# Feed-forward phase: run-time loops over batch chunks replaced by fully unrolled Python loops, with register counts and the helper semaphore removed

A Trainium2 kernel in raw Bass, reviewed for correctness before it was run.

## The reference

~~~python
import numpy as np
import jax
import jax.numpy as jnp
def _softmax(x, axis=-1):
    return jax.nn.softmax(x, axis=axis)
def _gelu(x):
    return jax.nn.gelu(x, approximate=True)
def _silu(x):
    return jax.nn.silu(x)
def _sigmoid(x):
    return jax.nn.sigmoid(x)
def _layernorm(x, axis=-1, eps=1e-05):
    m = jnp.mean(x, axis=axis, keepdims=True)
    v = jnp.var(x, axis=axis, keepdims=True)
    return (x - m) / jnp.sqrt(v + eps)
def _scatter_add(tgt, idx, src, axis=0):
    return tgt.at[idx].add(src)
def _segment_sum(src, seg, n):
    return jax.ops.segment_sum(src, seg, n)
kernel_name = 'mk_flamingo_gated_d1_seqx_r4_4a680b'
def setup_inputs(seed: int=0):
    np.random.seed(seed)
    _w = jnp.asarray
    def _rec_inputs():
        import jax
        import jax.numpy as jnp
        _rk = jax.random.key(seed)
        x = 7.22e-05 + 1 * jax.random.normal(jax.random.fold_in(_rk, 1), (16, 256, 256), jnp.float32)
        _lenS = 256 - jax.random.randint(jax.random.fold_in(_rk, 7), (16,), 0, max(1, 256 // 4) + 1, jnp.int32)
        _lenS2 = 256 - jax.random.randint(jax.random.fold_in(_rk, 8), (16,), 0, max(1, 256 // 4) + 1, jnp.int32)
        _ctx_1024P = jax.random.normal(jax.random.fold_in(_rk, 11), (16, 16, 256), jnp.float32)
        _ctx_1024c = jax.random.dirichlet(jax.random.fold_in(_rk, 511), 0.3 * jnp.ones((16,), jnp.float32), (16, 256))
        _ctx_1024t = jnp.einsum('bsk,bkd->bsd', _ctx_1024c, _ctx_1024P)
        _ctx_1024t = _ctx_1024t * jax.lax.rsqrt(jnp.mean(jnp.square(_ctx_1024t)) + 1e-12) * 0.953939
        ctx_1024 = 4.13588e-05 + 0.999923 * (_ctx_1024t + 0.3 * jax.random.normal(jax.random.fold_in(_rk, 611), (16, 256, 256), jnp.float32))
        _g = jax.random.normal(jax.random.fold_in(_rk, 9001), (2, 1), jnp.float32)
        _g = jnp.sign(_g) * jnp.maximum(jnp.abs(_g), 1.0) + (_g == 0) * 1.0
        g_xattn = _g[0]
        g_ffn = _g[1]
        return (x, ctx_1024, g_xattn, g_ffn)
    x, ctx_1024, g_xattn, g_ffn = _rec_inputs()
    def _L0_xattn_setup():
        import jax, jax.numpy as jnp
        import numpy as np
        EMBED_DIM = 256
        NUM_HEADS = 16
        HEAD_DIM = EMBED_DIM // NUM_HEADS
        key = jax.random.key(seed)
        ks = jax.random.split(key, 11)
        B, S, D = (4, 512, EMBED_DIM)
        scale = 1.0 / np.sqrt(D)
        inp = {'Q': jax.random.normal(ks[0], (B, S, D), jnp.float32), 'K': jax.random.normal(ks[1], (B, S, D), jnp.float32), 'V': jax.random.normal(ks[2], (B, S, D), jnp.float32), 'Wq': jax.random.normal(ks[3], (D, D), jnp.float32) * scale, 'bq': jax.random.normal(ks[4], (D,), jnp.float32) * 0.01, 'Wk': jax.random.normal(ks[5], (D, D), jnp.float32) * scale, 'bk': jax.random.normal(ks[6], (D,), jnp.float32) * 0.01, 'Wv': jax.random.normal(ks[7], (D, D), jnp.float32) * scale, 'bv': jax.random.normal(ks[8], (D,), jnp.float32) * 0.01, 'Wo': jax.random.normal(ks[9], (D, D), jnp.float32) * scale, 'bo': jax.random.normal(ks[10], (D,), jnp.float32) * 0.01}
        return inp
    _L0_xattn_all = _L0_xattn_setup()
    _L0_xattn_in = {k: v for k, v in _L0_xattn_all.items() if k in ('Wq', 'bq', 'Wk', 'bk', 'Wv', 'bv', 'Wo', 'bo')}
    del _L0_xattn_all
    def _L0_ffn_setup():
        import jax, jax.numpy as jnp
        import numpy as np
        BLOCK = 32
        W_BITS = 4
        ACT_BITS = 16
        def act_qdq(x):
            qmax = 2.0 ** (ACT_BITS - 1) - 1.0
            scale = jnp.maximum(jnp.max(jnp.abs(x)) / qmax, 1e-12)
            return jnp.clip(jnp.round(x / scale), -qmax - 1.0, qmax) * scale
        def fixed_qdq_u16(x):
            scale = 1.0 / 65536.0
            return jnp.clip(jnp.round(x / scale), 0.0, 65535.0) * scale
        def lpbq_dequant(w):
            O, I = w.shape
            qmax = 2.0 ** (W_BITS - 1) - 1.0
            wb = w.reshape(O, I // BLOCK, BLOCK)
            s = jnp.maximum(jnp.max(jnp.abs(wb), axis=-1, keepdims=True) / qmax, 1e-12)
            wq = jnp.clip(jnp.round(wb / s), -qmax - 1.0, qmax) * s
            return wq.reshape(O, I)
        key = jax.random.key(seed)
        k1, k2, k3, k4 = jax.random.split(key, 4)
        B, S, H, I = (2, 1024, 256, 768)
        x = jax.random.normal(k1, (B, S, H), jnp.float32)
        w_gate = jax.random.normal(k2, (I, H), jnp.float32) * 0.02
        w_up = jax.random.normal(k3, (I, H), jnp.float32) * 0.02
        w_down = jax.random.normal(k4, (H, I), jnp.float32) * 0.02
        return {'x': x, 'w_gate': w_gate, 'w_up': w_up, 'w_down': w_down}
    _L0_ffn_all = _L0_ffn_setup()
    _L0_ffn_in = {k: v for k, v in _L0_ffn_all.items() if k in ('w_gate', 'w_up', 'w_down')}
    del _L0_ffn_all
    return {'x': x, 'ctx_1024': ctx_1024, 'g_xattn': g_xattn, 'g_ffn': g_ffn, 'L0_xattn_Wq': _L0_xattn_in['Wq'], 'L0_xattn_bq': _L0_xattn_in['bq'], 'L0_xattn_Wk': _L0_xattn_in['Wk'], 'L0_xattn_bk': _L0_xattn_in['bk'], 'L0_xattn_Wv': _L0_xattn_in['Wv'], 'L0_xattn_bv': _L0_xattn_in['bv'], 'L0_xattn_Wo': _L0_xattn_in['Wo'], 'L0_xattn_bo': _L0_xattn_in['bo'], 'L0_ffn_w_gate': _L0_ffn_in['w_gate'], 'L0_ffn_w_up': _L0_ffn_in['w_up'], 'L0_ffn_w_down': _L0_ffn_in['w_down']}
def reference(x, ctx_1024, g_xattn, g_ffn, L0_xattn_Wq, L0_xattn_bq, L0_xattn_Wk, L0_xattn_bk, L0_xattn_Wv, L0_xattn_bv, L0_xattn_Wo, L0_xattn_bo, L0_ffn_w_gate, L0_ffn_w_up, L0_ffn_w_down):
    import jax
    import jax.numpy as jnp
    def _L0_xattn_ref(Q, K, V, Wq, bq, Wk, bk, Wv, bv, Wo, bo):
        import jax, jax.numpy as jnp
        import numpy as np
        EMBED_DIM = 256
        NUM_HEADS = 16
        HEAD_DIM = EMBED_DIM // NUM_HEADS
        B, S, D = Q.shape
        H, Hd = (NUM_HEADS, HEAD_DIM)
        q = Q @ Wq.T + bq
        k = K @ Wk.T + bk
        v = V @ Wv.T + bv
        q = q.reshape(B, S, H, Hd).transpose(0, 2, 1, 3)
        k = k.reshape(B, S, H, Hd).transpose(0, 2, 1, 3)
        v = v.reshape(B, S, H, Hd).transpose(0, 2, 1, 3)
        scores = jnp.einsum('bhqd,bhkd->bhqk', q, k) / jnp.sqrt(jnp.float32(Hd))
        attn = jax.nn.softmax(scores, axis=-1)
        out = jnp.einsum('bhqk,bhkd->bhqd', attn, v)
        out = out.transpose(0, 2, 1, 3).reshape(B, S, D)
        return out @ Wo.T + bo
    def _L0_ffn_ref(x, w_gate, w_up, w_down):
        import jax, jax.numpy as jnp
        import numpy as np
        BLOCK = 32
        W_BITS = 4
        ACT_BITS = 16
        def act_qdq(x):
            qmax = 2.0 ** (ACT_BITS - 1) - 1.0
            scale = jnp.maximum(jnp.max(jnp.abs(x)) / qmax, 1e-12)
            return jnp.clip(jnp.round(x / scale), -qmax - 1.0, qmax) * scale
        def fixed_qdq_u16(x):
            scale = 1.0 / 65536.0
            return jnp.clip(jnp.round(x / scale), 0.0, 65535.0) * scale
        def lpbq_dequant(w):
            O, I = w.shape
            qmax = 2.0 ** (W_BITS - 1) - 1.0
            wb = w.reshape(O, I // BLOCK, BLOCK)
            s = jnp.maximum(jnp.max(jnp.abs(wb), axis=-1, keepdims=True) / qmax, 1e-12)
            wq = jnp.clip(jnp.round(wb / s), -qmax - 1.0, qmax) * s
            return wq.reshape(O, I)
        x = act_qdq(x)
        up = act_qdq(x @ lpbq_dequant(w_up).T)
        gate = act_qdq(x @ lpbq_dequant(w_gate).T)
        sig = fixed_qdq_u16(jax.nn.sigmoid(gate))
        gate = act_qdq(gate * sig)
        o = act_qdq(gate * up)
        return o @ lpbq_dequant(w_down).T
    x = x + jnp.tanh(g_xattn[0]) * _L0_xattn_ref(_layernorm(x, axis=-1), ctx_1024, ctx_1024, L0_xattn_Wq, L0_xattn_bq, L0_xattn_Wk, L0_xattn_bk, L0_xattn_Wv, L0_xattn_bv, L0_xattn_Wo, L0_xattn_bo)
    x = x + jnp.tanh(g_ffn[0]) * _L0_ffn_ref(_layernorm(x, axis=-1), L0_ffn_w_gate, L0_ffn_w_up, L0_ffn_w_down)
    return x
_drawn_inputs = setup_inputs
def setup_inputs(seed=0):
    import zlib
    import numpy as np
    out = dict(_drawn_inputs(seed))
    spreads = {}
    factors = {'L0_xattn_bq': 35.621, 'L0_xattn_bk': 64.0, 'L0_xattn_bv': 8.0, 'L0_xattn_bo': 7.816}
    for name, (base, spread) in spreads.items():
        noise = np.random.default_rng([zlib.crc32(name.encode()), seed]).standard_normal(out[name].shape)
        drawn = base * np.exp(spread * noise) if base else spread * noise
        out[name] = jnp.asarray(drawn.astype(out[name].dtype))
    for name, factor in factors.items():
        out[name] = (out[name] * factor).astype(out[name].dtype)
    return out
~~~

## The kernel before

This version passed the check below.

Parts that the change does not touch are left out, as marked.

~~~python
from contextlib import ExitStack
import concourse.bass as bass
from concourse import mybir
ALU = mybir.AluOpType
ACT = mybir.ActivationFunctionType
AX = mybir.AxisListType
F32 = mybir.dt.float32
F16 = mybir.dt.float16
I16 = mybir.dt.int16
U16 = mybir.dt.uint16
RMAX = bass.bass_isa.ReduceOp.absmax
P = 128
EPS = 1e-5
WS = 16.0
FS = 256.0
MS = 64.0
HD = 16
NH = 16
PAIRS = NH // 2
QMAX = 32767.0
BLOCK = 32
LEVELS = 65536.0
def attention(nc, t, x, ctx, out):
    NB, S, D = x.shape
    KT = S // P
    UNITS = PAIRS * KT
    SPAN = range(-3, NB + 2)
    FIRST = 3
    LAST = FIRST + 3 * ((NB - 4 - FIRST) // 3) - 1
# ... lines 30 to 32 left out
    qk_dram = nc.dram_tensor("qk_dram", (3, 4, 2, HD, 4 * KT * S), F16, kind="Internal").ap()
    rec_dram = nc.dram_tensor("rec_dram", (3, 4, 4 * S), F32, kind="Internal").ap()
    with ExitStack() as es:
        def sb(name, shape, dt):
            return es.enter_context(nc.sbuf_tensor(name, shape, dt))
        def pb(name, shape, dt):
            return es.enter_context(nc.psum_tensor(name, shape, dt))
        def sem(name):
            return es.enter_context(nc.semaphore(name))
# ... lines 42 to 94 left out
        F = t["w_gate"].shape[0]
        NW = F * D // P
        NBLK = NW // BLOCK
# ... lines 98 to 191 left out
        def count(n):
            return max(n, 0) if isinstance(n, int) else n
        def held(eng, n):
            if isinstance(n, int):
                return max(n, 0)
            eng.reg_mov(counts[eng.engine], n)
            eng.wait_ge(ident_set, 1)
            return counts[eng.engine]
        def upto(it, k):
# ... lines 201 to 203 left out
        def first(it, at):
            return isinstance(it, int) and it == at
        def iterations(eng, body):
            for it in SPAN:
                if it < FIRST:
# ... lines 209 to 217 left out
        def _(sp):
# ... lines 219 to 235 left out
            def load_weights(i):
                name, cols = (("w_gate", D), ("w_up", D), ("w_down", F))[i]
                sp.dma_start(wn[i].rearrange("p (f d) -> p f d", d=cols),
                             t[name].rearrange("(f p) d -> p f d", p=P)).then_inc(wn_loaded, 16)
            def body(it, b):
                n = (b + 2) % 3
                if first(it, NB - 4):
# ... lines 243 to 259 left out
                if has(it, -2):
                    sp.wait_ge(y_done, held(sp, upto(it, -2)))
                    sp.dma_start(ov[it - 2], y[:]).then_inc(y_stored, 16)
                if has(it, 0):
                    sp.wait_ge(mh_done, held(sp, 2 * it + 2))
# ... lines 265 to 315 left out
        def _(pe):
            def split_product(o, lh, ll, rh, rl, last):
                terms = [(l, r, k) for l, r in ((lh, rh), (lh, rl), (ll, rh)) for k in range(last)]
                for n, (l, r, k) in enumerate(terms):
# ... lines 320 to 332 left out
            def turn_max(bank, b, hf):
                for tt in range(KT):
                    mm = nc.tensor.transpose(bank[0:8, 0, tt * P:(tt + 1) * P],
                                             negm[:, b, tt, 8 * hf:8 * hf + 8], ident[:])
                mm.then_inc(mt_done, 1)
            def turn_weights(k):
                i, part, half_ = k // 4, k % 4 // 2, k % 2
                pe.wait_ge(w_high, i + 1)
                pe.wait_ge(w_low, i + 1)
                pe.wait_ge(w_kept, max(k - 1, 0))
                bank = s_ps[k % 2][:].rearrange("p a b -> p (a b)").bitcast(F16)
                for f in range(6):
                    if i < 2:
                        at0 = f * D + half_ * P
                    else:
                        at0 = f % 2 * F + (3 * half_ + f // 2) * P
                    mm = nc.tensor.transpose(bank[:, f * P:(f + 1) * P], wq[:, i % 2, part, at0:at0 + P], t["ident16"][:])
                mm.then_inc(w_turned, 1)
            def values(bat, b, u):
# ... lines 352 to 354 left out
                for kt in range(KT):
                    for c in range(4):
                        mm = nc.tensor.matmul(pv_ps[32 * c:32 * c + 32, u % 2, :],
                                              vt[:, b, kt, 8 * (c // 2) + 2 * u + c % 2, :],
                                              pt[:, u % 2, c // 2, kt, c % 2, :],
                                              start=kt == 0, stop=kt == KT - 1)
                mm.then_inc(pv_done, 1)
            pe.wait_ge(ident_set, 2)
            def body(it, b):
                for j in range(PAIRS):
                    bank = misc[j % 2]
# ... lines 366 to 381 left out
                    if first(it, -2) and j == 5:
# ... lines 383 to 385 left out
                        for u in range(4):
                            mm = nc.tensor.matmul(bank[:, 0, :], bvw[:, u, :], wof[:, u, :], start=u == 0, stop=u == 3)
                        mm.then_inc(bvo_done, 1)
                    if j == 3 and has(it, 2):
# ... lines 390 to 421 left out
                    if has(it, 1):
# ... lines 423 to 425 left out
                        for tt in range(KT):
                            pe.wait_ge(max_done, count(16 * (it + 1) + 2 * j + tt - 1))
                            for r in range(2):
                                mm = nc.tensor.matmul(s_ps[tt][:, r, :], qst[0:96, n, r, j, tt * P:(tt + 1) * P],
                                                      kst[0:96, n, j, :], start=True, stop=True)
                            mm.then_inc(s_done, 1)
                    if j == 0 and has(it, -1):
                        values(it - 1, (b + 2) % 3, 3)
                    if has(it, 0):
# ... lines 435 to 440 left out
                        for kt in range(KT):
                            u = KT * j + kt
                            pe.wait_ge(exp_done, count(UNITS * it + u - 2))
                            nc.tensor.matmul(st_ps[(b + u) % 3][:], kst[:, b, j, kt * P:(kt + 1) * P],
                                             qst[:, b, :, j, :], start=True, stop=True).then_inc(st_done, 1)
                    if first(it, NB) and 1 <= j <= 4:
# ... lines 447 to 453 left out
                    if j in (2, 4, 6) and has(it, 0):
                        if j == 2:
                            pe.wait_ge(v_taken, count(it + 1))
                        values(it, b, j // 2 - 1)
            iterations(nc.tensor, body)
        @block.scalar
        def _(act):
# ... lines 461 to 482 left out
            def high(i, bank, done):
                for e in range(2):
                    op = nc.scalar.activation(qk[:, 2 * i, e, :], bank[:, e, :], ACT.Identity, bias=bqk_s[:, i, e:e + 1])
                op.then_inc(done, 1)
            def body(it, b):
                for j in range(PAIRS):
                    if j == 0 and has(it, 2):
# ... lines 490 to 549 left out
                    if j == 4 and has(it, 0):
                        take(it, b, 0)
            iterations(nc.scalar, body)
        @block.vector
        def _(dve):
# ... lines 555 to 572 left out
            def blocks(a):
                return a.rearrange("p (k w) -> p k w", w=BLOCK)
            def wide(a):
                return a[:].rearrange("p (k o) -> p k o", o=1).broadcast_to((P, NBLK, BLOCK))
            def block_scales(i):
                dve.wait_ge(wn_loaded, 16 * (i + 1))
                nc.vector.tensor_reduce(bm[:], blocks(wn[i]), AX.X, ALU.max, apply_absolute_value=True).then_inc(blk_max, 1)
                dve.wait_ge(blk_max, i + 1)
                nc.vector.tensor_scalar(bs[:], bm[:], 1.0 / 7.0, 1e-12, ALU.mult, ALU.max).then_inc(blk_scaled, 1)
                dve.wait_ge(blk_scaled, 2 * i + 1)
                nc.vector.reciprocal(bi[:], bs[:]).then_inc(blk_inv, 1)
                nc.vector.tensor_scalar(bf[:], bs[:], FS, None, ALU.mult).then_inc(blk_scaled, 1)
            def to_integers(i):
                dve.wait_ge(blk_inv, i + 1)
                nc.vector.tensor_tensor(blocks(wi[:]), blocks(wn[i]), wide(bi), ALU.mult).then_inc(w_int, 1)
                dve.wait_ge(w_int, i + 1)
                nc.vector.tensor_scalar(wi[:], wi[:], 7.0, -8.0, ALU.min, ALU.max).then_inc(w_clipped, 1)
            def from_integers(i):
                dve.wait_ge(w_clipped, i + 1)
# ... lines 592 to 600 left out
            def low(i, bank, done):
# ... lines 602 to 605 left out
                op.then_inc(done, 1)
            def body(it, b):
                def row_maxima(j, tt):
                    if has(it, 1):
                        dve.wait_ge(s_done, count(16 * (it + 1) + 2 * j + tt + 1))
                        lo = 8 * (j // 4) + j % 4
                        nc.vector.tensor_reduce(negm[:, (b + 1) % 3, tt, lo:lo + 5:4], s_ps[tt][:], AX.X, ALU.max,
                                                negate=True).then_inc(max_done, 1)
                for j in range(PAIRS):
                    if j == 7 and has(it, -2):
# ... lines 616 to 622 left out
                        dve.wait_ge(lmax_done, upto(it, -2))
                        nc.vector.tensor_reduce(t["lnmax"][:], ln[:], AX.XY, ALU.max,
                                                apply_absolute_value=True).then_inc(lmax_tmp, 1)
                        dve.wait_ge(lmax_tmp, upto(it, -2))
                        nc.vector.tensor_tensor(lmax[:], lmax[:], t["lnmax"][:], ALU.max).then_inc(lmax_done, 1)
                    row_maxima(j, 0)
                    if j == 6 and has(it, -1):
# ... lines 630 to 649 left out
                    if j == 4 and has(it, 2):
                        dve.wait_ge(kh_done, upto(it, 2))
                        low(1, misc[0], kl_done)
                    if j == 5 and has(it, 4) and not first(it, -3):
                        normal_stats(it + 4, (b + 1) % 3)
                    if j == 0 and has(it, 2):
# ... lines 656 to 698 left out
                    if j == 7 and has(it, -1):
# ... lines 700 to 703 left out
                        nc.vector.scalar_tensor_tensor(out=y[:], in0=misc[1][:], scalar=tgs[:, 0:1], in1=xb[:],
                                                       op0=ALU.mult, op1=ALU.add).then_inc(y_done, 1)
            iterations(nc.vector, body)
        @block.gpsimd
        def _(pool):
            nc.gpsimd.memset(ident[:], 0.0).then_inc(ident_set, 1)
            pool.wait_ge(ident_set, 1)
            nc.gpsimd.affine_select(out=ident[:], in_=ident[:], compare_op=ALU.not_equal, fill=1.0, base=0,
                                    pattern=[[-1, P]], channel_multiplier=1).then_inc(ident_set, 1)
            nc.gpsimd.memset(vt[:, :, :, :, HD:32], 0.0).then_inc(ident_set, 1)
            pool.wait_ge(ident_set, 3)
            nc.gpsimd.memset(vt[:, :, :, :, HD:HD + 1], 1.0).then_inc(consts_set, 1)
            pool.wait_ge(consts_set, 2)
            def root(var, eps_out, out_, first, second, batches):
                nc.gpsimd.tensor_scalar(eps_out[:], var, EPS, 1.0, ALU.add, ALU.mult).then_inc(first, 1)
                pool.wait_ge(first, held(pool, batches))
                nc.gpsimd.tensor_tensor(out_[:], eps_out[:], half[:], ALU.pow).then_inc(second, 1)
            def body(it, b):
                n = (b + 2) % 3
                if has(it, 3):
                    pool.wait_ge(mv_done, held(pool, KT * upto(it, 3)))
                    root(mv[:, :, 1], ve, rstd, ve_done, rstd_done, upto(it, 3))
                if has(it, 3) and not first(it, -3):
                    pool.wait_ge(rstd_done, held(pool, upto(it, 3)))
                    pool.wait_ge(xt_done, held(pool, upto(it, 2)))
                    for tt in range(KT):
                        op = nc.gpsimd.tensor_scalar(xn[:, tt, :], xt[:, b, tt, :], mv[:, tt, 0:1],
                                                     rstd[:, tt:tt + 1], ALU.subtract, ALU.mult)
                    op.then_inc(xn_ready, 1)
                if has(it, -1):
                    if first(it, 1):
                        pool.wait_ge(gate_scaled, 3)
                    pool.wait_ge(xr_loaded, held(pool, 16 * upto(it, -1)))
                    pool.wait_ge(y_done, held(pool, upto(it, -2)))
                    nc.gpsimd.tensor_tensor(xb[:], xr[:], tbo[:].rearrange("p (o d) -> p o d", o=1).broadcast_to((P, KT, D)),
                                            ALU.add).then_inc(xb_done, 1)
                if has(it, -1):
                    pool.wait_ge(rec_loaded, held(pool, 16 * upto(it, -1)))
                    pool.wait_ge(al_done, held(pool, upto(it, -2)))
                    nc.gpsimd.tensor_tensor(at[:], ot[:, n], recb[:], ALU.mult).then_inc(at_done, 1)
                if has(it, -2):
                    pool.wait_ge(mv2_done, held(pool, KT * upto(it, -2)))
                    root(mv2[:, :, 1], ve2, rstd2, ve2_done, rstd2_done, upto(it, -2))
                if has(it, -2) and not first(it, NB + 1):
                    pool.wait_ge(rstd2_done, held(pool, upto(it, -2)))
                    pool.wait_ge(lmax_tmp, held(pool, upto(it, -3)))
                    pool.wait_ge(ln_stored, held(pool, 16 * upto(it, -3)))
                    for tt in range(KT):
                        nc.gpsimd.tensor_scalar(ln[:, tt, :], y[:, tt, :], mv2[:, tt, 0:1], rstd2[:, tt:tt + 1],
                                                ALU.subtract, ALU.mult).then_inc(ln_done, 1)
                if first(it, -2):
                    pool.wait_ge(xn_ready, 2)
                    nc.gpsimd.memset(kst[96:97], MS).then_inc(row_set, 1)
                    pool.wait_ge(row_set, 1)
                if first(it, -3):
                    for n in range(3):
                        nc.gpsimd.memset(qst[:, n], 0.0).then_inc(consts_set, 1)
            iterations(nc.gpsimd, body)
            pool.wait_ge(lmax_done, NB + 1)
            nc.gpsimd.partition_all_reduce(t["lmaxall"][:], lmax[:], P, RMAX).then_inc(lmax_tmp, 1)
            pool.wait_ge(lmax_tmp, NB + 1)
def feed_forward(nc, t, out):
    NB, S, D = out.shape
    F = t["w_gate"].shape[0]
    KT = S // P
    DT = D // P
    FT = F // P
    CB = 2
    CW = CB * S
    NC = NB // CB
    PR = FT // 2
    ov = out.rearrange("b (p t) d -> b p t d", t=KT)
    with ExitStack() as es:
        def sb(name, shape, dt):
            return es.enter_context(nc.sbuf_tensor(name, shape, dt))
        def sem(name):
            return es.enter_context(nc.semaphore(name))
        ident, wgt, wut, wdt = t["ident16"], t["wgt"], t["wut"], t["wdt"]
        xq = sb("xq", [P, 2, NC, DT, CW], F16)
        scal = sb("scal", [P, 16], F32)
        cmax = sb("cmax", [P, 4, NC * PR], F32)
        vmax = sb("vmax", [P, 4, 2], F32)
        gb = sb("gb", [P, NC, FT, CW], F32)
        h3 = sb("h3", [P, 2, FT, CW], F16)
        ps = es.enter_context(nc.psum_tensor("pairs", [P, 4, 2, CW], F32))
        xi = h3[:].rearrange("p d f w -> p (d f w)")[:, 0:2 * CB * KT * D].bitcast(I16).rearrange(
            "p (d b t e) -> p d b t e", d=2, b=CB, t=KT)
        words = t["lnall"]
        ia = words[:, 0:6, :].rearrange("p b c -> p (b c)").bitcast(I16).rearrange("p (d f w) -> p d f w", d=2, f=FT)
        ib = words[:, 6:12, :].rearrange("p b c -> p (b c)").bitcast(I16).rearrange("p (d f w) -> p d f w", d=2, f=FT)
        yb = words[:, 12:16, :].rearrange("p (d b) c -> p d b c", d=2)
        always = sem("f_always")
        x_int = sem("f_x_int")
        xt_turned = sem("f_xt_turned")
        xt_high = sem("f_xt_high")
        xt_low = sem("f_xt_low")
        chain = sem("f_chain")
        part_max = sem("f_part_max")
        all_max = sem("f_all_max")
        g_done = sem("f_g_done")
        g_kept = sem("f_g_kept")
        g_max = sem("f_g_max")
        qg_done = sem("f_qg_done")
        sig_done = sem("f_sig_done")
        sq_done = sem("f_sq_done")
        p2_done = sem("f_p2_done")
# ... lines 810 to 815 left out
        p3_done = sem("f_p3_done")
        p3_max = sem("f_p3_max")
        q3_done = sem("f_q3_done")
        h3_done = sem("f_h3_done")
        l3_done = sem("f_l3_done")
        d_done = sem("f_d_done")
        z_done = sem("f_z_done")
        y_loaded = [sem(f"f_y_loaded{d}") for d in range(2)]
        z_stored = [sem(f"f_z_stored{d}") for d in range(2)]
        counts = {e.engine: e.alloc_register("count_ffn") for e in (nc.gpsimd, nc.sync, nc.scalar, nc.vector)}
        def held(eng, n):
            if isinstance(n, int):
                return n
            eng.reg_mov(counts[eng.engine], n)
            eng.wait_ge(always, 1)
            return counts[eng.engine]
        SX, KX, SG, KG, SU, KU, S2, K2, S3, K3, KD, TMP = range(12)
        def col(k):
            return scal[:, k:k + 1]
        def rounds(eng, first, last, body):
            with eng.Fori(first, last, 2) as i:
                for d in range(2):
                    body(i + d, d)
        def gate_rounds(eng, body):
            rounds(eng, 0, NC - 5, body)
            for c in range(NC - 4, NC):
                body(c, c % 2)
        def ahead(c, k):
            return not isinstance(c, int) or c + k < NC
        block = es.enter_context(nc.Block())
        @block.tensor
        def _(pe):
            def turn(c, d):
                pe.wait_ge(x_int, c + 1)
                bank = ps[:, 3, d].bitcast(F16)
                for e in range(DT):
                    for k in range(CB * KT):
                        mm = nc.tensor.transpose(bank[:, e * CW + k * P:e * CW + (k + 1) * P],
                                                 xi[:, d, k // KT, k % KT, e * P:(e + 1) * P].bitcast(F16), ident[:])
                mm.then_inc(xt_turned, 1)
            def products(w, c, p):
                for k in range(2):
                    f = 2 * p + k
                    terms = [(a, b, dt) for a, b in ((0, 0), (0, 1), (1, 0)) for dt in range(DT)]
                    for n, (a, b, dt) in enumerate(terms):
                        mm = nc.tensor.matmul(ps[:, p, k, :], w[:, a, dt, f * P:(f + 1) * P],
                                              xq[:, b, c, dt, :], start=n == 0, stop=n == len(terms) - 1)
                return mm
            turn(0, 0)
            turn(1, 1)
            def gate(c, d):
                pe.wait_ge(xt_low, c + 1)
                if ahead(c, 2):
                    turn(c + 2, d)
                for p in range(PR):
                    pe.wait_ge(g_kept, PR * c + p + 1)
                    products(wgt, c, p).then_inc(g_done, 1)
            gate_rounds(nc.tensor, gate)
            pe.wait_ge(g_kept, PR * NC + PR)
            def up(c, d):
                for p in range(PR):
                    pe.wait_ge(u_max, PR * c + p + 1)
                    products(wut, c, p).then_inc(u_done, 1)
            rounds(nc.tensor, 0, NC - 1, up)
            def up_again(c, d):
                for p in range(PR):
                    pe.wait_ge(u_max, PR * NC + p + 1)
                    pe.wait_ge(qu_done, PR * c + p + 1)
                    products(wut, c, p).then_inc(u2_done, 1)
            rounds(nc.tensor, 0, NC - 1, up_again)
            def down(c, d):
                for b in range(CB):
                    pe.wait_ge(h3_done, CB * c + b + 1)
                    pe.wait_ge(z_done, CB * c + b + 1)
                    for tt in range(KT):
                        tok = (b * KT + tt) * P
                        terms = [(l, h, f) for l, h in ((0, 0), (0, 1), (1, 0)) for f in range(FT)]
                        for n, (l, h, f) in enumerate(terms):
                            src = (h3, ia)[l]
                            if l and tt == 0 and f == 0:
                                pe.wait_ge(l3_done, CB * c + b + 1 + 2 * CB)
                            lh = src[:, d, f, tok:tok + P]
                            if l:
                                lh = lh.bitcast(F16)
                            mm = nc.tensor.matmul(ps[:, 2 + d, b, tt * D:(tt + 1) * D], lh, wdt[:, h, f, :],
                                                  start=n == 0, stop=n == len(terms) - 1)
                    mm.then_inc(d_done, 1)
            pe.sem_inc(d_done, 2 * CB)
            rounds(nc.tensor, 0, NC - 1, down)
        @block.scalar
        def _(act):
            act.sem_inc(g_kept, PR)
            act.sem_inc(qu_done, PR)
            def high(c, d):
                act.wait_ge(xt_turned, c + 1)
                nc.scalar.copy(xq[:, 0, c], ps[:, 3, d].bitcast(I16).rearrange("p (e w) -> p e w", e=DT)
                               ).then_inc(xt_high, 1)
            high(0, 0)
            def keep(c, d):
                if ahead(c, 1):
                    high(c + 1, 1 - d)
                for p in range(PR):
                    act.wait_ge(g_done, held(act, PR * c + p + 1))
                    nc.scalar.copy(gb[:, c, 2 * p:2 * p + 2, :], ps[:, p]).then_inc(g_kept, 1)
            gate_rounds(nc.scalar, keep)
            act.wait_ge(chain, 2 + 4)
            def gate_int(c, d):
                act.wait_ge(p2_done, PR * c + PR)
                nc.scalar.activation(ia[:, d], gb[:, c], ACT.Copy, scale=col(KG)).then_inc(qg_done, 1)
            def gate(c, d):
                act.wait_ge(qg_done, held(act, c + 1))
                nc.scalar.activation(gb[:, c], ia[:, d], ACT.Sigmoid, scale=col(SG)).then_inc(sig_done, 1)
                act.wait_ge(sig_done, held(act, c + 1))
                nc.scalar.activation(ib[:, d].bitcast(U16), gb[:, c], ACT.Copy, scale=LEVELS).then_inc(sq_done, 1)
                if ahead(c, 1):
                    gate_int(c + 1, 1 - d)
            gate_int(0, 0)
            rounds(nc.scalar, 0, NC - 3, gate)
            gate(NC - 2, 0)
            gate(NC - 1, 1)
            def up_integers(c, d):
                for p in range(PR):
                    act.wait_ge(u2_done, PR * c + p + 1)
                    nc.scalar.activation(ia[:, d, 2 * p:2 * p + 2, :], ps[:, p], ACT.Copy, scale=col(KU)
                                         ).then_inc(qu_done, 1)
            def gate_integers(c, d):
                for p in range(PR):
                    nc.scalar.activation(ib[:, d, 2 * p:2 * p + 2], gb[:, c, 2 * p:2 * p + 2], ACT.Copy, scale=col(K2)
                                         ).then_inc(q2_done, 1)
            act.wait_ge(chain, 2 + 4 + 4)
            act.wait_ge(p2_done, PR * (NC - 1) + 2 * PR)
            up_integers(0, 0)
            act.wait_ge(chain, 2 + 4 + 4 + 4)
            gate_integers(0, 0)
            up_integers(1, 1)
            gate_integers(1, 1)
            def integers(c, d):
                act.wait_ge(p3_done, PR * c - PR)
                gate_integers(c, d)
                up_integers(c, d)
            rounds(nc.scalar, 2, NC - 1, integers)
            act.wait_ge(chain, 2 + 4 + 4 + 4 + 4)
            def last(c, d):
                for b in range(CB):
                    tok = slice(b * S, (b + 1) * S)
                    act.wait_ge(l3_done, CB * c + b + 1)
                    nc.scalar.activation(ib[:, d, :, tok], gb[:, c, :, tok], ACT.Copy, scale=col(K3)).then_inc(q3_done, 1)
                    act.wait_ge(q3_done, held(act, CB * c + b + 1))
                    act.wait_ge(d_done, held(act, CB * c + b + 1))
                    nc.scalar.copy(h3[:, d, :, tok], ib[:, d, :, tok]).then_inc(h3_done, 1)
            rounds(nc.scalar, 0, NC - 1, last)
        @block.vector
        def _(dve):
            links = [0]
            def linked(op):
                op.then_inc(chain, 1)
                links[0] += 1
                dve.wait_ge(chain, links[0])
            def scale(m, unit, imm, s, k):
                linked(nc.vector.tensor_scalar(col(TMP), m, unit, imm / QMAX, ALU.mult, ALU.mult))
                linked(nc.vector.tensor_scalar(col(s), col(TMP), 1e-12, None, ALU.max))
                linked(nc.vector.reciprocal(col(TMP), col(s)))
                linked(nc.vector.tensor_scalar(col(k), col(TMP), unit, imm, ALU.mult, ALU.mult))
            dve.sem_inc(u_max, PR)
            dve.sem_inc(p2_done, 2 * PR)
            dve.sem_inc(l3_done, 2 * CB)
            dve.sem_inc(z_done, 2 * CB)
            dve.sem_inc(always, 1)
            linked(nc.vector.tensor_scalar(col(SX), t["lmaxall"][:], 1.0 / QMAX, 1e-12, ALU.mult, ALU.max))
            linked(nc.vector.reciprocal(col(KX), col(SX)))
            def integers(c, d):
                nc.vector.tensor_scalar(xi[:, d].rearrange("p b t e -> p b (t e)"), words[:, bass.ds(CB * c, CB)],
                                        col(KX), None, ALU.mult).then_inc(x_int, 1)
            def low(c, d):
                dve.wait_ge(xt_high, c + 1)
                nc.vector.tensor_tensor(xq[:, 1, c], ps[:, 3, d].bitcast(I16).rearrange("p (e w) -> p e w", e=DT),
                                        xq[:, 0, c], ALU.subtract).then_inc(xt_low, 1)
            def whole(i, width):
                nc.vector.tensor_reduce(vmax[:, i, 0:1], cmax[:, i, 0:width], AX.X, ALU.max).then_inc(part_max, 1)
            integers(0, 0)
            integers(1, 1)
            low(0, 0)
            dve.wait_ge(xt_turned, 1)
            integers(2, 0)
            def gate_max(c, d):
                if ahead(c, 1):
                    low(c + 1, 1 - d)
                if ahead(c, 3):
                    dve.wait_ge(xt_turned, c + 2)
                    integers(c + 3, 1 - d)
                dve.wait_ge(g_kept, PR * c + PR + PR)
                nc.vector.tensor_reduce(cmax[:, 0, bass.ds(c, 1)], gb[:, c], AX.XY, ALU.max,
                                        apply_absolute_value=True).then_inc(g_max, 1)
            gate_rounds(nc.vector, gate_max)
            dve.wait_ge(g_max, NC)
            whole(0, NC)
            dve.wait_ge(all_max, 1)
            scale(vmax[:, 0, 1:2], col(SX), 1.0 / FS, SG, KG)
            def up_max(c):
                for p in range(PR):
                    dve.wait_ge(u_done, PR * c + p + 1)
                    nc.vector.tensor_reduce(cmax[:, 1, bass.ds(PR * c + p, 1)], ps[:, p], AX.XY, ALU.max,
                                            apply_absolute_value=True).then_inc(u_max, 1)
            def gated(c, d):
                dve.wait_ge(sq_done, c + 1)
                for p in range(PR + 1):
                    if p < PR:
                        nc.vector.tensor_tensor(gb[:, c, 2 * p:2 * p + 2], ia[:, d, 2 * p:2 * p + 2],
                                                ib[:, d, 2 * p:2 * p + 2].bitcast(U16), ALU.mult).then_inc(p2_done, 1)
                    if p > 0:
                        dve.wait_ge(p2_done, PR * c + p + 2 * PR)
                        nc.vector.tensor_reduce(cmax[:, 2, bass.ds(PR * c + p - 1, 1)], gb[:, c, 2 * p - 2:2 * p], AX.XY,
                                                ALU.max, apply_absolute_value=True).then_inc(p2_max, 1)
            def both(c, d):
                up_max(c)
                gated(c - 1, d)
            up_max(0)
            rounds(nc.vector, 1, NC - 2, both)
            up_max(NC - 1)
            dve.wait_ge(u_max, PR * NC + PR)
            whole(1, PR * NC)
            gated(NC - 2, 0)
            dve.wait_ge(all_max, 2)
            scale(vmax[:, 1, 1:2], col(SX), 1.0 / FS, SU, KU)
            gated(NC - 1, 1)
            dve.wait_ge(p2_max, PR * NC)
            whole(2, PR * NC)
            dve.wait_ge(all_max, 3)
            scale(vmax[:, 2, 1:2], col(SG), 1.0 / LEVELS, S2, K2)
            def products(c, d):
                for p in range(PR + 1):
                    if p < PR:
                        dve.wait_ge(q2_done, PR * c + p + 1)
                        dve.wait_ge(qu_done, PR * c + p + 1 + PR)
                        nc.vector.tensor_tensor(gb[:, c, 2 * p:2 * p + 2], ia[:, d, 2 * p:2 * p + 2],
                                                ib[:, d, 2 * p:2 * p + 2], ALU.mult).then_inc(p3_done, 1)
                    if p > 0:
                        dve.wait_ge(p3_done, PR * c + p)
                        nc.vector.tensor_reduce(cmax[:, 3, bass.ds(PR * c + p - 1, 1)], gb[:, c, 2 * p - 2:2 * p], AX.XY,
                                                ALU.max, apply_absolute_value=True).then_inc(p3_max, 1)
            rounds(nc.vector, 0, NC - 1, products)
            dve.wait_ge(p3_max, PR * NC)
            whole(3, PR * NC)
            nc.vector.tensor_tensor(col(KD), col(S2), col(SU), ALU.mult).then_inc(p3_max, 1)
            dve.wait_ge(p3_max, PR * NC + 1)
            dve.wait_ge(all_max, 4)
            scale(vmax[:, 3, 1:2], col(KD), 1.0, S3, K3)
            linked(nc.vector.tensor_scalar(col(KD), col(S3), t["tgf"][:, 0:1], 1.0 / FS, ALU.mult, ALU.mult))
            def last_low(c, d):
                for b in range(CB):
                    tok = slice(b * S, (b + 1) * S)
                    dve.wait_ge(h3_done, CB * c + b + 1)
                    dve.wait_ge(d_done, CB * c + b + 1)
                    nc.vector.tensor_tensor(ia[:, d, :, tok].bitcast(F16), ib[:, d, :, tok], h3[:, d, :, tok],
                                            ALU.subtract).then_inc(l3_done, 1)
            def residual(c, d):
                for b in range(CB):
                    dve.wait_ge(y_loaded[d], 8 * (c - d) + 16)
                    dve.wait_ge(d_done, CB * c + b + 1 + 2 * CB)
                    nc.vector.scalar_tensor_tensor(out=yb[:, d, b, :], in0=ps[:, 2 + d, b, :], scalar=col(KD),
                                                   in1=yb[:, d, b, :], op0=ALU.mult, op1=ALU.add).then_inc(z_done, 1)
            def last(c, d):
                if ahead(c, 1):
                    last_low(c + 1, 1 - d)
                residual(c, d)
            last_low(0, 0)
            rounds(nc.vector, 0, NC - 3, last)
            last(NC - 2, 0)
            last(NC - 1, 1)
        @block.gpsimd
        def _(pool):
            def over_partitions(i):
                pool.wait_ge(part_max, i + 1)
                nc.gpsimd.partition_all_reduce(vmax[:, i, 1:2], vmax[:, i, 0:1], P, RMAX).then_inc(all_max, 1)
            for i in range(4):
                over_partitions(i)
            def body(c, d):
                pool.wait_ge(z_stored[d], held(pool, 8 * CB * (c - d) + 16))
                pool.dma_start(yb[:, d], ov[bass.ds(CB * c, CB)].rearrange("b p t d -> p b (t d)")
                               ).then_inc(y_loaded[d], 16)
            rounds(nc.gpsimd, 0, NC - 1, body)
        @block.sync
        def _(sp):
            def body(c, d):
                for b in range(CB):
                    sp.wait_ge(z_done, held(sp, CB * c + b + 1 + 2 * CB))
                    sp.dma_start(ov[CB * c + b], yb[:, d, b].rearrange("p (t d) -> p t d", t=KT)
                                 ).then_inc(z_stored[d], 16)
            for d in range(2):
                sp.sem_inc(z_stored[d], 16)
            rounds(nc.sync, 0, NC - 1, body)
            for d in range(2):
                sp.wait_ge(z_stored[d], held(sp, 16 * NB // 2 + 16))
def build(nc, a, out):
    NB, S, D = out.shape
    F = a["w_gate"].shape[0]
    with ExitStack() as es:
        def sb(name, shape, dt):
            a[name] = es.enter_context(nc.sbuf_tensor(name, shape, dt))
        sb("lnall", [P, NB, S // P * D], F32)
        sb("lnmax", [P, 1], F32)
        sb("lmaxall", [P, 1], F32)
# ... lines 1118 to 1124 left out
def kernel(x, ctx_1024, g_xattn, g_ffn, L0_xattn_Wq, L0_xattn_bq, L0_xattn_Wk, L0_xattn_bk, L0_xattn_Wv, L0_xattn_bv,
           L0_xattn_Wo, L0_xattn_bo, L0_ffn_w_gate, L0_ffn_w_up, L0_ffn_w_down):
    import numpy as np
    import concourse.bacc as bacc
    from concourse.bass_utils import run_bass_kernel_spmd
    def columns(v):
        return np.asarray(v).reshape(-1, P).T
    arrays = {
        "x": x, "ctx": ctx_1024, "gx": g_xattn, "gf": g_ffn,
# ... lines 1134 to 1140 left out
    for name, a in arrays.items():
        a = np.ascontiguousarray(a)
        feed["in_" + name] = a
        aps[name] = nc.dram_tensor("in_" + name, a.shape, mybir.dt.from_np(a.dtype), kind="ExternalInput").ap()
    out = nc.dram_tensor("out_0", x.shape, F32, kind="ExternalOutput").ap()
    build(nc, aps, out)
    r = run_bass_kernel_spmd(nc, [feed], core_ids=[0])
    return r.results[0]["out_0"]
~~~

## The change

The feed-forward block walked its eight chunks with run-time loops of two chunks a trip, and semaphore targets that depended on the loop variable went through a register. This version unrolls every walk with one helper, `chunks(first, last, body)`, which gives each body the chunk number and its buffer half. All waits, slices and DMA addresses become plain constants, so `held`, the `count_ffn` registers, the `always` semaphore and the `bass.ds` slices go away. The arithmetic and the synchronisation protocol are meant to stay the same, with no loop or register overhead.

~~~diff
--- before.py
+++ after.py
@@ -791,9 +791,8 @@
         words = t["lnall"]
         ia = words[:, 0:6, :].rearrange("p b c -> p (b c)").bitcast(I16).rearrange("p (d f w) -> p d f w", d=2, f=FT)
         ib = words[:, 6:12, :].rearrange("p b c -> p (b c)").bitcast(I16).rearrange("p (d f w) -> p d f w", d=2, f=FT)
         yb = words[:, 12:16, :].rearrange("p (d b) c -> p d b c", d=2)
-        always = sem("f_always")
         x_int = sem("f_x_int")
         xt_turned = sem("f_xt_turned")
         xt_high = sem("f_xt_high")
         xt_low = sem("f_xt_low")
@@ -821,28 +820,16 @@
         d_done = sem("f_d_done")
         z_done = sem("f_z_done")
         y_loaded = [sem(f"f_y_loaded{d}") for d in range(2)]
         z_stored = [sem(f"f_z_stored{d}") for d in range(2)]
-        counts = {e.engine: e.alloc_register("count_ffn") for e in (nc.gpsimd, nc.sync, nc.scalar, nc.vector)}
-        def held(eng, n):
-            if isinstance(n, int):
-                return n
-            eng.reg_mov(counts[eng.engine], n)
-            eng.wait_ge(always, 1)
-            return counts[eng.engine]
         SX, KX, SG, KG, SU, KU, S2, K2, S3, K3, KD, TMP = range(12)
         def col(k):
             return scal[:, k:k + 1]
-        def rounds(eng, first, last, body):
-            with eng.Fori(first, last, 2) as i:
-                for d in range(2):
-                    body(i + d, d)
-        def gate_rounds(eng, body):
-            rounds(eng, 0, NC - 5, body)
-            for c in range(NC - 4, NC):
+        def chunks(first, last, body):
+            for c in range(first, last + 1):
                 body(c, c % 2)
         def ahead(c, k):
-            return not isinstance(c, int) or c + k < NC
+            return c + k < NC
         block = es.enter_context(nc.Block())
         @block.tensor
         def _(pe):
             def turn(c, d):
@@ -869,21 +856,21 @@
                     turn(c + 2, d)
                 for p in range(PR):
                     pe.wait_ge(g_kept, PR * c + p + 1)
                     products(wgt, c, p).then_inc(g_done, 1)
-            gate_rounds(nc.tensor, gate)
+            chunks(0, NC - 1, gate)
             pe.wait_ge(g_kept, PR * NC + PR)
             def up(c, d):
                 for p in range(PR):
                     pe.wait_ge(u_max, PR * c + p + 1)
                     products(wut, c, p).then_inc(u_done, 1)
-            rounds(nc.tensor, 0, NC - 1, up)
+            chunks(0, NC - 1, up)
             def up_again(c, d):
                 for p in range(PR):
                     pe.wait_ge(u_max, PR * NC + p + 1)
                     pe.wait_ge(qu_done, PR * c + p + 1)
                     products(wut, c, p).then_inc(u2_done, 1)
-            rounds(nc.tensor, 0, NC - 1, up_again)
+            chunks(0, NC - 1, up_again)
             def down(c, d):
                 for b in range(CB):
                     pe.wait_ge(h3_done, CB * c + b + 1)
                     pe.wait_ge(z_done, CB * c + b + 1)
@@ -900,9 +887,9 @@
                             mm = nc.tensor.matmul(ps[:, 2 + d, b, tt * D:(tt + 1) * D], lh, wdt[:, h, f, :],
                                                   start=n == 0, stop=n == len(terms) - 1)
                     mm.then_inc(d_done, 1)
             pe.sem_inc(d_done, 2 * CB)
-            rounds(nc.tensor, 0, NC - 1, down)
+            chunks(0, NC - 1, down)
         @block.scalar
         def _(act):
             act.sem_inc(g_kept, PR)
             act.sem_inc(qu_done, PR)
@@ -914,24 +901,24 @@
             def keep(c, d):
                 if ahead(c, 1):
                     high(c + 1, 1 - d)
                 for p in range(PR):
-                    act.wait_ge(g_done, held(act, PR * c + p + 1))
+                    act.wait_ge(g_done, PR * c + p + 1)
                     nc.scalar.copy(gb[:, c, 2 * p:2 * p + 2, :], ps[:, p]).then_inc(g_kept, 1)
-            gate_rounds(nc.scalar, keep)
+            chunks(0, NC - 1, keep)
             act.wait_ge(chain, 2 + 4)
             def gate_int(c, d):
                 act.wait_ge(p2_done, PR * c + PR)
                 nc.scalar.activation(ia[:, d], gb[:, c], ACT.Copy, scale=col(KG)).then_inc(qg_done, 1)
             def gate(c, d):
-                act.wait_ge(qg_done, held(act, c + 1))
+                act.wait_ge(qg_done, c + 1)
                 nc.scalar.activation(gb[:, c], ia[:, d], ACT.Sigmoid, scale=col(SG)).then_inc(sig_done, 1)
-                act.wait_ge(sig_done, held(act, c + 1))
+                act.wait_ge(sig_done, c + 1)
                 nc.scalar.activation(ib[:, d].bitcast(U16), gb[:, c], ACT.Copy, scale=LEVELS).then_inc(sq_done, 1)
                 if ahead(c, 1):
                     gate_int(c + 1, 1 - d)
             gate_int(0, 0)
-            rounds(nc.scalar, 0, NC - 3, gate)
+            chunks(0, NC - 3, gate)
             gate(NC - 2, 0)
             gate(NC - 1, 1)
             def up_integers(c, d):
                 for p in range(PR):
@@ -952,19 +939,19 @@
             def integers(c, d):
                 act.wait_ge(p3_done, PR * c - PR)
                 gate_integers(c, d)
                 up_integers(c, d)
-            rounds(nc.scalar, 2, NC - 1, integers)
+            chunks(2, NC - 1, integers)
             act.wait_ge(chain, 2 + 4 + 4 + 4 + 4)
             def last(c, d):
                 for b in range(CB):
                     tok = slice(b * S, (b + 1) * S)
                     act.wait_ge(l3_done, CB * c + b + 1)
                     nc.scalar.activation(ib[:, d, :, tok], gb[:, c, :, tok], ACT.Copy, scale=col(K3)).then_inc(q3_done, 1)
-                    act.wait_ge(q3_done, held(act, CB * c + b + 1))
-                    act.wait_ge(d_done, held(act, CB * c + b + 1))
+                    act.wait_ge(q3_done, CB * c + b + 1)
+                    act.wait_ge(d_done, CB * c + b + 1)
                     nc.scalar.copy(h3[:, d, :, tok], ib[:, d, :, tok]).then_inc(h3_done, 1)
-            rounds(nc.scalar, 0, NC - 1, last)
+            chunks(0, NC - 1, last)
         @block.vector
         def _(dve):
             links = [0]
             def linked(op):
@@ -979,13 +966,12 @@
             dve.sem_inc(u_max, PR)
             dve.sem_inc(p2_done, 2 * PR)
             dve.sem_inc(l3_done, 2 * CB)
             dve.sem_inc(z_done, 2 * CB)
-            dve.sem_inc(always, 1)
             linked(nc.vector.tensor_scalar(col(SX), t["lmaxall"][:], 1.0 / QMAX, 1e-12, ALU.mult, ALU.max))
             linked(nc.vector.reciprocal(col(KX), col(SX)))
             def integers(c, d):
-                nc.vector.tensor_scalar(xi[:, d].rearrange("p b t e -> p b (t e)"), words[:, bass.ds(CB * c, CB)],
+                nc.vector.tensor_scalar(xi[:, d].rearrange("p b t e -> p b (t e)"), words[:, CB * c:CB * c + CB],
                                         col(KX), None, ALU.mult).then_inc(x_int, 1)
             def low(c, d):
                 dve.wait_ge(xt_high, c + 1)
                 nc.vector.tensor_tensor(xq[:, 1, c], ps[:, 3, d].bitcast(I16).rearrange("p (e w) -> p e w", e=DT),
@@ -1003,19 +989,19 @@
                 if ahead(c, 3):
                     dve.wait_ge(xt_turned, c + 2)
                     integers(c + 3, 1 - d)
                 dve.wait_ge(g_kept, PR * c + PR + PR)
-                nc.vector.tensor_reduce(cmax[:, 0, bass.ds(c, 1)], gb[:, c], AX.XY, ALU.max,
+                nc.vector.tensor_reduce(cmax[:, 0, c:c + 1], gb[:, c], AX.XY, ALU.max,
                                         apply_absolute_value=True).then_inc(g_max, 1)
-            gate_rounds(nc.vector, gate_max)
+            chunks(0, NC - 1, gate_max)
             dve.wait_ge(g_max, NC)
             whole(0, NC)
             dve.wait_ge(all_max, 1)
             scale(vmax[:, 0, 1:2], col(SX), 1.0 / FS, SG, KG)
             def up_max(c):
                 for p in range(PR):
                     dve.wait_ge(u_done, PR * c + p + 1)
-                    nc.vector.tensor_reduce(cmax[:, 1, bass.ds(PR * c + p, 1)], ps[:, p], AX.XY, ALU.max,
+                    nc.vector.tensor_reduce(cmax[:, 1, PR * c + p:PR * c + p + 1], ps[:, p], AX.XY, ALU.max,
                                             apply_absolute_value=True).then_inc(u_max, 1)
             def gated(c, d):
                 dve.wait_ge(sq_done, c + 1)
                 for p in range(PR + 1):
@@ -1023,15 +1009,15 @@
                         nc.vector.tensor_tensor(gb[:, c, 2 * p:2 * p + 2], ia[:, d, 2 * p:2 * p + 2],
                                                 ib[:, d, 2 * p:2 * p + 2].bitcast(U16), ALU.mult).then_inc(p2_done, 1)
                     if p > 0:
                         dve.wait_ge(p2_done, PR * c + p + 2 * PR)
-                        nc.vector.tensor_reduce(cmax[:, 2, bass.ds(PR * c + p - 1, 1)], gb[:, c, 2 * p - 2:2 * p], AX.XY,
+                        nc.vector.tensor_reduce(cmax[:, 2, PR * c + p - 1:PR * c + p], gb[:, c, 2 * p - 2:2 * p], AX.XY,
                                                 ALU.max, apply_absolute_value=True).then_inc(p2_max, 1)
             def both(c, d):
                 up_max(c)
                 gated(c - 1, d)
             up_max(0)
-            rounds(nc.vector, 1, NC - 2, both)
+            chunks(1, NC - 2, both)
             up_max(NC - 1)
             dve.wait_ge(u_max, PR * NC + PR)
             whole(1, PR * NC)
             gated(NC - 2, 0)
@@ -1050,11 +1036,11 @@
                         nc.vector.tensor_tensor(gb[:, c, 2 * p:2 * p + 2], ia[:, d, 2 * p:2 * p + 2],
                                                 ib[:, d, 2 * p:2 * p + 2], ALU.mult).then_inc(p3_done, 1)
                     if p > 0:
                         dve.wait_ge(p3_done, PR * c + p)
-                        nc.vector.tensor_reduce(cmax[:, 3, bass.ds(PR * c + p - 1, 1)], gb[:, c, 2 * p - 2:2 * p], AX.XY,
+                        nc.vector.tensor_reduce(cmax[:, 3, PR * c + p - 1:PR * c + p], gb[:, c, 2 * p - 2:2 * p], AX.XY,
                                                 ALU.max, apply_absolute_value=True).then_inc(p3_max, 1)
-            rounds(nc.vector, 0, NC - 1, products)
+            chunks(0, NC - 1, products)
             dve.wait_ge(p3_max, PR * NC)
             whole(3, PR * NC)
             nc.vector.tensor_tensor(col(KD), col(S2), col(SU), ALU.mult).then_inc(p3_max, 1)
             dve.wait_ge(p3_max, PR * NC + 1)
@@ -1078,9 +1064,9 @@
                 if ahead(c, 1):
                     last_low(c + 1, 1 - d)
                 residual(c, d)
             last_low(0, 0)
-            rounds(nc.vector, 0, NC - 3, last)
+            chunks(0, NC - 3, last)
             last(NC - 2, 0)
             last(NC - 1, 1)
         @block.gpsimd
         def _(pool):
@@ -1089,24 +1075,24 @@
                 nc.gpsimd.partition_all_reduce(vmax[:, i, 1:2], vmax[:, i, 0:1], P, RMAX).then_inc(all_max, 1)
             for i in range(4):
                 over_partitions(i)
             def body(c, d):
-                pool.wait_ge(z_stored[d], held(pool, 8 * CB * (c - d) + 16))
-                pool.dma_start(yb[:, d], ov[bass.ds(CB * c, CB)].rearrange("b p t d -> p b (t d)")
+                pool.wait_ge(z_stored[d], 8 * CB * (c - d) + 16)
+                pool.dma_start(yb[:, d], ov[CB * c:CB * c + CB].rearrange("b p t d -> p b (t d)")
                                ).then_inc(y_loaded[d], 16)
-            rounds(nc.gpsimd, 0, NC - 1, body)
+            chunks(0, NC - 1, body)
         @block.sync
         def _(sp):
             def body(c, d):
                 for b in range(CB):
-                    sp.wait_ge(z_done, held(sp, CB * c + b + 1 + 2 * CB))
+                    sp.wait_ge(z_done, CB * c + b + 1 + 2 * CB)
                     sp.dma_start(ov[CB * c + b], yb[:, d, b].rearrange("p (t d) -> p t d", t=KT)
                                  ).then_inc(z_stored[d], 16)
             for d in range(2):
                 sp.sem_inc(z_stored[d], 16)
-            rounds(nc.sync, 0, NC - 1, body)
+            chunks(0, NC - 1, body)
             for d in range(2):
-                sp.wait_ge(z_stored[d], held(sp, 16 * NB // 2 + 16))
+                sp.wait_ge(z_stored[d], 16 * NB // 2 + 16)
 def build(nc, a, out):
     NB, S, D = out.shape
     F = a["w_gate"].shape[0]
     with ExitStack() as es:
~~~

## The check

The check is the build for the chip, then a run in the instruction-level simulator with its race detector on. The run must end, and the outputs must be finite and agree with the reference within bounds. The ways it can end:

A. it passes
B. a data race: two accesses to the same memory (SBUF, PSUM or DRAM) that nothing orders, a PSUM bank conflict among them
C. a semaphore race: a wait that different increments can meet, or an increment or clear that is not ordered with a wait and can change what the wait sees
D. deadlock or hang: instructions wait on each other for ever, whether the build finds the cycle, the simulator stops, or the run times out
E. NaN or inf turns up in an output or on the way
F. wrong values: finite, but they differ from the reference by more than the check allows
G. a read of memory that was never written or still holds another tile's data, or an access out of bounds
H. the build refuses the kernel: no space, an operand or instruction that the hardware rules do not allow, or a check of the builder such as low-precision accumulation
I. the chip stops the program with an error

## The review, before the run

Sizes: NB = 16, CB = 2, so NC = 8. FT = 6, PR = 3 and CW = 512.

**Trip counts.** Each old loop ran `first, first+2, …` with two bodies a trip. The ranges 0..7, 0..5, 1..6 and 2..7 all have even length, so `range(first, last + 1)` visits the same chunks. `gate_rounds` covered 0..3 and then 4..7, which equals `chunks(0, NC - 1, …)`. Safe.

**`ahead`.** It used to return True for a run-time `c`. The largest such cases were `c = 3, k = 3` (6 < 8) and `c = 5, k = 1` (6 < 8), so the integer test gives the same answers. Safe.

**`held` / `always`.** `always` only separated a `reg_mov` from its use. The real orderings rest on `g_done`, `qg_done`, `z_done` and similar semaphores, whose targets are unchanged. Safe.

**Slices.** `cmax[:, 2, PR * c + p - 1:PR * c + p]` has width 1 and the same start as before. `words[:, CB * c:CB * c + CB]` and the `ov` slice also match. Safe.

**Semaphore totals.** Each body runs equally often and increments as before. `gated` gives 3 to `p2_done` per chunk on top of the initial 6, so no wait starves.

**Buffer half.** The old helper passed `body(i + d, d)`, so `d` counted from the loop's start. The new one passes `c % 2`. They agree when `first` is even: 0 everywhere, and 2 for ScalarE's `integers`.

They disagree for the one loop that starts at 1, `chunks(1, NC - 2, both)`. There `both(c, d)` calls `gated(c - 1, d)`.
- Before: c = 1 gave d = 0, so `gated(0, 0)`; then `gated(1, 1)`, and so on.
- After: c = 1 gives d = 1, so `gated(0, 1)`; then `gated(1, 0)`, up to `gated(5, 0)`.

ScalarE still fills half `c % 2`: `gate_int(0, 0)` and `gate(0, 0)` use `ia[:, 0]` and `ib[:, 0]`. VectorE therefore multiplies the wrong halves for chunks 0 to 5. The explicit tails `gated(NC - 2, 0)` and `gated(NC - 1, 1)` remain right.

**What orders the wrong half?**
- VectorE in `gated(0, 1)` waits only on `sq_done >= 1`, the end of chunk 0's last ScalarE step, and then reads `ia[:, 1, …]` and `ib[:, 1, …]`.
- Right after that step ScalarE issues `gate_int(1, 1)`, which writes `ia[:, 1]`. Its guard is `p2_done >= PR * c + PR` = 6, already met by `dve.sem_inc(p2_done, 2 * PR)`.
- `gate(1, 1)` then writes `ib[:, 1]` behind `qg_done` and `sig_done`, which only ScalarE raises.

So a VectorE read and a ScalarE write of the same SBUF bytes have no edge between them. They also probably overlap in time, because both are released by the same `sq_done` step. One chunk of `ia` is 3072 elements per partition, about 2.7 µs on ScalarE.

The next trip repeats it. `gated(1, 0)` waits for `sq_done >= 2` and reads half 0, while `gate_int(2, 0)` needs only `p2_done >= 9`, which is the end of `gated(0, …)`.

**Other outcomes.** `ia` and `ib` alias `t["lnall"]`, which attention filled, so the early read is not of unwritten memory. The data are int16, so no NaN arises. The counts, the wait targets and each engine's order of instructions stay as in the version that passed, so nothing hangs. Without a detector the products would mix chunks and the output would be wrong, but the detector should report first.

**Reuse elsewhere.** `last_low`, `down` and `residual` reuse halves two chunks later, behind `l3_done`, `d_done` and `z_done` with initial credits of 4. Their loops start at 0, so they are sound. `products` starts at 0 and matches ScalarE's `up_integers` and `gate_integers`. `xi` halves are guarded by `xt_turned`. ScalarE's same-engine reads after writes keep their waits.

**Least trusted place:** `chunks(1, NC - 2, both)` together with `gated(c - 1, d)`.

Chances: A 3%, B 88%, C 1%, D 1%, E 1%, F 4%, G 1%, H 1%, I 0%.

Forecast: B

## The result

The version failed with a data race.

~~~text
RaceCondition: Single-core race (core 0)
READ(lnall) without proper synchronization with prior op WRITE(lnall) which is Activation instruction #505, but this READ is only synchronized with Activation instructions through #504.
Prior Instruction I-7260 : ACT Activation wait:S[f_p2_done]>=6 out=[dt.int16@lnall_set+3072:[[16384, 128], [1, 3072]]] in=[dt.float32@gb_set+3072:[[24576, 128], [1, 3072]], 0, dt.float32@scal_set+3:[[16, 128], [1, 1]], 0] func=ActivationFunctionType.Copy  update:S[f_qg_done]++1
Current Instruction I-7543 : DVE TensorTensor wait:S[f_sq_done]>=1 out=[dt.float32@gb_set:[[24576, 128], [1, 1024]]] in=[dt.int16@lnall_set+3072:[[16384, 128], [1, 1024]], dt.uint16@lnall_set+9216:[[16384, 128], [1, 1024]]] op=AluOpType.mult  update:S[f_p2_done]++1
~~~

## The repair

A later version passed the same check. Against the failing version:

~~~diff
--- before.py
+++ after.py
@@ -820,19 +820,19 @@
         d_done = sem("f_d_done")
         z_done = sem("f_z_done")
         y_loaded = [sem(f"f_y_loaded{d}") for d in range(2)]
         z_stored = [sem(f"f_z_stored{d}") for d in range(2)]
         SX, KX, SG, KG, SU, KU, S2, K2, S3, K3, KD, TMP = range(12)
         def col(k):
             return scal[:, k:k + 1]
         def chunks(first, last, body):
             for c in range(first, last + 1):
-                body(c, c % 2)
+                body(c, (c - first) % 2)
         def ahead(c, k):
             return c + k < NC
         block = es.enter_context(nc.Block())
         @block.tensor
         def _(pe):
             def turn(c, d):
                 pe.wait_ge(x_int, c + 1)
                 bank = ps[:, 3, d].bitcast(F16)
                 for e in range(DT):
~~~

## Why

**The fault.** The old helper called `body(i + d, d)`, so `d` was the parity of a chunk's position counted from the loop's first chunk. The new one calls `body(c, c % 2)`, the parity of the chunk number. The two agree when `first` is even. Exactly one loop starts at an odd number: `chunks(1, NC - 2, both)`.

Its body is `def both(c, d)`, which calls `gated(c - 1, d)`. `d` is therefore meant for chunk `c - 1`, not chunk `c`. At c = 1 the old code ran `gated(0, 0)`; the new code runs `gated(0, 1)`. All six trips of this loop, chunks 0 to 5, read the other half of `ia` and `ib`. ScalarE still fills half `c % 2`, because it starts with `gate_int(0, 0)` and its loop starts at 0.

**How the message comes about.** One half of `ia` is FT × CW = 6 × 512 = 3072 int16 elements. `ib` starts six batches of 512 fp32 words into `lnall`, at int16 element 6144.

- The current instruction writes `gb_set` from offset 0, which is chunk 0 and p = 0. It reads `lnall_set+3072` and `lnall_set+9216`, which are half 1 of `ia` and half 1 of `ib`. It waits for `f_sq_done` >= 1. This is the first product of `gated(0, 1)`.
- The prior instruction reads `gb_set+3072`, which is chunk 1, writes `lnall_set+3072`, and waits for `f_p2_done` >= 6. With PR = 3 that is `PR * c + PR` at c = 1, so it is `gate_int(1, 1)`.

In ScalarE's code `gate(0, 0)` first issues the activation that raises `sq_done` to 1, then calls `gate_int(1, 1)`. A wait for `sq_done` >= 1 covers the former and not the latter. That fits the tool's "#505" against "only synchronized … through #504". ScalarE's own guard is no help, since `dve.sem_inc(p2_done, 2 * PR)` already supplies the 6.

**The repair.** Its only changed line is `body(c, (c - first) % 2)`. At first = 1 and c = 1 it gives d = 0, so `gated(0, 0)` is back. Loops starting at 0 or 2 get the same `d` as in the failing version.

This is a cure. VectorE again reads the half whose filling `sq_done` reports. The next write of half 0 is `gate_int(2, 0)`, which waits for `p2_done` >= 9. That is the initial 6 plus the three products of chunk 0, so it protects the read just made.

An extra wait could at most have silenced the report. Chunk 0's products would still have been formed from half 1.

The rest of the change has no part in the fault: the removal of `held`, `always` and the registers, the constant slices, and the integer `ahead`. The passing version keeps all of it.

**Not settled.** Only the first report is shown. By the code, the later trips repeat the pattern, and the read of `ib` half 1 is equally unordered against the write that `gate(1, 1)` makes there; no run shows either. The values that a run without the detector would produce were not run. The message shows a missing order, not that the two accesses overlapped in time.

## On a chip

Yes, by the code: `gated(0, 1)` multiplies whatever half 1 holds into chunk 0's products, which is wrong whichever engine comes first, and the result would also depend on timing. The Trainium skill's architecture overview says that engines run in parallel and synchronise only through semaphores, and no semaphore here joins the two accesses. No chip run is shown.

## The review in hindsight

The review named the cause, the colliding pair and the letter. The deciding step was comparing the old `body(i + d, d)` with the new `c % 2` at each loop's start value, finding the single odd start, and following `d` into `gated(c - 1, d)`. It then checked that ScalarE's guard `p2_done >= 6` was already met, which turned a wrong index into a race.

One claim went further than the code. It said that the two accesses "also probably overlap in time, because both are released by the same `sq_done` step". `gate_int(1, 1)` is not released by `sq_done`; it merely follows that activation on ScalarE. VectorE must also finish `up_max(1)`, with its three waits on `u_done`, before it reaches `gated(0, 1)`. Overlap was not worked out and was not needed, since the missing order was enough for the report.

## What to carry to other kernels

When a run-time loop unrolled by two is replaced by a flat loop, check whether the buffer index was counted from the loop's start or from the absolute trip number. Test every loop whose start is odd, and every body that handles `c - 1` or `c + 1` while passing the index on unchanged. Then compare, for one early trip, the half that the reader uses with the half that the writer fills: balanced semaphore counts do not show that the two agree.
